# A change to a kernel

A Trainium2 kernel in raw Bass. Each change is traced through the code before it is run; then its result is given, and at the end why.

## The inputs

From the reference program:

~~~python
kernel_name = 'mk_xattn_ffn_d1_seqx_r4_1ec210'
~~~

The reference program's inputs, by name, type and shape:

~~~text
x: float32 [4, 512, 512]
ctx_512: float32 [4, 1601, 128]
L0_xattn_Wq: float32 [2048, 512]
L0_xattn_w_kc_q: float32 [16, 128, 384]
L0_xattn_w_kc_kv: float32 [16, 128, 128]
L0_xattn_W_qr: float32 [16, 384, 64]
L0_xattn_W_kr: float32 [16, 128, 64]
L0_xattn_Wo: float32 [512, 2048]
L0_ffn_router_w: float32 [512, 8]
L0_ffn_router_b: float32 [8]
L0_ffn_expert_w: float32 [8, 512, 512]
L0_ffn_expert_b: float32 [8, 512]
L0_ffn_proj_w: float32 [512, 512]
L0_ffn_proj_b: float32 [512]
L0_ffn_norm_w: float32 [512]
~~~

## The kernel

This version passes the check below. Parts that the changes do not touch are left out, as marked.

~~~python
from contextlib import ExitStack
import numpy as np
import concourse.bass as bass
from concourse import mybir
F32 = mybir.dt.float32
F32R = mybir.dt.float32r
U32 = mybir.dt.uint32
ACT = mybir.ActivationFunctionType
ALU = mybir.AluOpType
AX = mybir.AxisListType
P = 128
B, S, D = 4, 512, 512
L, C = 1601, 128
H, K, CQ, R = 16, 128, 384, 64
# ... lines 15 to 17 left out
ST = S // P
KD = D // P
QT = CQ // P
# ... lines 21 to 24 left out
NT = B * ST
LN_EPS, RMS_EPS = 1e-5, 1e-6
WQ = D + CQ
PF, PL = 16 * B, 8
class Place:
    def __init__(self, h, n, p):
        self.h, self.n, self.p = h, n, p
    def has(self, d):
        return self.h is None or 0 <= self.h + d < H
def heads_of(eng, b, step):
    n0 = b * H
    for h in (0, 1):
        step(Place(h, n0 + h, h % 2))
# ... lines 38 to 44 stand in the diff
        step(0, p, p, True)
    with eng.Fori(1, H // 2) as i:
        for p in (0, 1):
            step(i, p, i * 2 + p, False)
def build(nc, x, kv, w_first, w_fold, w_score, router_w, router_b, expert_w, expert_b, proj_w,
          proj_b, norm_w, rope_q, rope_k, iota, out):
    with ExitStack() as ctx:
        sem = lambda name: ctx.enter_context(nc.semaphore(name))
        x1_dram = nc.dram_tensor("x1_scratch", (P, NT, D), F32).ap()
        fold_g = nc.dram_tensor("g_scratch", (H, P, CQ), F32).ap()
        fold_o = nc.dram_tensor("wo_scratch", (H, P, D), F32).ap()
        folds_stored = sem("folds_stored")
        x1_stored = sem("x1_stored")
        with ExitStack() as mem:
            fold_weights(nc, mem, sem, w_fold, w_score, fold_g, fold_o, folds_stored)
        with ExitStack() as mem:
            attention(nc, mem, sem, x, kv, w_first, fold_g, fold_o, rope_q, rope_k, folds_stored,
                      x1_dram, x1_stored)
        with ExitStack() as mem:
            experts(nc, mem, sem, x1_dram, x1_stored, router_w, router_b, expert_w, expert_b,
                    proj_w, proj_b, norm_w, iota, out)
def fold_weights(nc, mem, sem, w_fold, w_score, fold_g, fold_o, folds_stored):
    sb = lambda name, shape, dt=F32: mem.enter_context(nc.sbuf_tensor(name, shape, dt))
# ... lines 68 to 70 left out
    bank = [mem.enter_context(nc.psum_tensor(f"fold_ps{i}", [P, 512], F32)) for i in range(4)]
    loaded, made_g, made_o = [sem("fold_loaded0"), sem("fold_loaded1")], sem("made_g"), sem("made_o")
    copied_g, copied_o = sem("copied_g"), sem("copied_o")
    with nc.Block() as block:
# ... lines 75 to 105 left out
        def _(act):
            def step(i, p, n, first):
# ... lines 108 to 113 left out
                act.dma_start(fold_g[bass.ds(n, 1)].rearrange("a p n -> (a p) n"), fold_out[p][:, 0:CQ]).then_inc(folds_stored, 16)
                act.dma_start(fold_o[bass.ds(n, 1)].rearrange("a p n -> (a p) n"), fold_out[p][:, CQ:CQ + D]).then_inc(folds_stored, 16)
            pairs(act, step)
def attention(nc, mem, sem, x, kv, w_first, fold_g, fold_o, rope_q, rope_k, folds_stored, x1_dram,
              x1_stored):
    sb = lambda name, shape, dt=F32: mem.enter_context(nc.sbuf_tensor(name, shape, dt))
# ... lines 120 to 123 left out
    wq = pair("wq", [P, WQ + CQ])
    wo = pair("wo", [P, D])
    qk = pair("qk", [P, S])
    qr = pair("qr", [P, QT, S])
    qc = [pair(f"qc{p}", [P, S]) for p in (0, 1)]
    ctxT = pair("ctxT", [P, S])
    e32 = [sb(f"e32_{p}", [P, L + 1]) for p in (0, 1)]
    x1 = sb("x1", [P, ST, D])
    xn = [sb(f"xn{p}", [P, D]) for p in (0, 1)]
    kv_in = sb("kv_in", [P, LT, C])
    wq_in = sb("wq_in", [P, WQ + CQ])
    wo_in = sb("wo_in", [P, D])
    cos_q = sb("cos_q", [P, QT, S])
    sin_q = sb("sin_q", [P, QT, S])
    straight = sb("straight", [P, QT, S])
# ... lines 139 to 145 stand in the diff
    recip = sb("recip", [P, 2, ST])
    stats = sb("stats", [P, ST, 6])
    mv = sb("mv", [P, ST, 2])
    var = sb("var", [P, ST])
    std = sb("std", [P, ST])
    rstd = sb("rstd", [P, ST])
# ... lines 152 to 156 left out
    psum = lambda name, shape: mem.enter_context(nc.psum_tensor(name, shape, F32))
    score_bank = psum("score_bank", [P, 4, 512])
    turn_bank = [psum(f"turn_bank{i}", [P, 4, P]) for i in (0, 1)]
    ctx_bank = psum("ctx_bank", [P, S])
    item_bank = psum("item_bank", [P, 512])
    tables_in, kv_loaded, krope_in, x_in = sem("tables_in"), sem("kv_loaded"), sem("krope_in"), sem("x_in")
    wq_loaded, wo_loaded = sem("wq_loaded"), sem("wo_loaded")
    ident_zero, ident_ready, pad_ready = sem("ident_zero"), sem("ident_ready"), sem("pad_ready")
    stat_made, var_ready, eps_added, std_ready, rstd_ready, xn_ready = (sem("stat_made"), sem("var_ready"),
        sem("eps_added"), sem("std_ready"), sem("rstd_ready"), sem("xn_ready"))
# ... lines 167 to 179 stand in the diff
    with nc.Block() as block:
        @block.sync
        def _(sp):
            sp.dma_start(cos_q[:], rope_q[0]).then_inc(tables_in, 16)
            sp.dma_start(sin_q[:], rope_q[1]).then_inc(tables_in, 16)
            sp.wait_ge(pad_ready, 1)
            sp.wait_ge(folds_stored, 32 * H)
            one = lambda t, h: t[bass.ds(h, 1)].rearrange("a p n -> (a p) n")
            def load_batch(b, first):
                kv_b = kv[bass.ds(b, 1)]
                if not first:
                    sp.wait_ge(kv_mult, b * 3)
                sp.dma_start(kv_in[:, 0:LT - 1, :], kv_b[:, 0:(LT - 1) * P].rearrange("a (t p) c -> p (a t) c", p=P)).then_inc(kv_loaded, 16)
                sp.dma_start(kv_in[0:LR, LT - 1, :], kv_b[:, (LT - 1) * P:L].rearrange("a p c -> (a p) c")).then_inc(kv_loaded, 16)
                if not first:
                    sp.wait_ge(pv_done, b * 2 * H)
                sp.dma_start(cos_k[:], rope_k[0]).then_inc(krope_in, 16)
                sp.dma_start(sin_k[:], rope_k[1]).then_inc(krope_in, 16)
                if not first:
                    sp.wait_ge(x1_stored, b * 16)
                sp.dma_start(x1[:], x[bass.ds(b, 1)].rearrange("a (t p) d -> p (a t) d", p=P)).then_inc(x_in, 16)
                def load_first(h, free):
                    if free is not None:
                        sp.wait_ge(wq_lo, free)
                    sp.dma_start(wq_in[:, 0:WQ], one(w_first, h)).then_inc(wq_loaded, 16)
                    sp.dma_start(wq_in[:, WQ:WQ + CQ], one(fold_g, h)).then_inc(wq_loaded, 16)
                def load_out(h, free):
                    if free is not None:
                        sp.wait_ge(wo_lo, free)
                    sp.dma_start(wo_in[:], one(fold_o, h)).then_inc(wo_loaded, 16)
                load_first(0, None if first else b * H)
                load_first(1, b * H + 1)
                load_out(0, None if first else b * H)
                with sp.Fori(2, H) as h:
                    load_first(h, b * H + h)
                    load_out(h - 1, b * H + h - 1)
                load_out(H - 1, b * H + H - 1)
            load_batch(0, True)
            with sp.Fori(1, B) as b:
                load_batch(b, False)
        @block.gpsimd
        def _(pool):
            nc.gpsimd.memset(ident[:], 0.0).then_inc(ident_zero, 1)
            nc.gpsimd.memset(kv_in[:, LT - 1, :], 0.0).then_inc(pad_ready, 1)
# ... lines 224 to 236 stand in the diff
                nc.tensor.matmul(out, w[0], xx[0], start=first, stop=False)
                nc.tensor.matmul(out, w[0], xx[1], start=False, stop=False)
                return nc.tensor.matmul(out, w[1], xx[0], start=False, stop=last)
            def chain_a(n):
                pe.wait_ge(wq_lo, n + 1)
                for k in range(KD):
                    w = [t[:, k * P:(k + 1) * P] for t in wq]
                    mm = split_product(item_bank[:], w, [t[:, k, :] for t in xnT], k == 0, k == KD - 1)
                mm.then_inc(qa_ready, 1)
            def chain_b(n, m):
                if m == 0:
                    pe.wait_ge(qa_lo, n + 1)
                else:
                    pe.wait_ge(rope_mult, n * 3 + m)
                w = [t[:, D + m * P:D + (m + 1) * P] for t in wq]
# ... lines 252 to 261 stand in the diff
            def scores(at, t, c):
                lo, width, _ = CHUNKS[c]
                if t == 0 and c == 0:
                    pe.wait_ge(qc_lo, at.n + 1)
                if t > 0 or at.h != 0:
# ... lines 267 to 277 stand in the diff
                mm.then_inc(e_turned, 1)
            def context(n, half, part, first=False):
                out = ctx_bank[:, half * HW:(half + 1) * HW]
                if part == 0:
                    pe.wait_ge(e_lo, n * 16 + (8 * half + 8))
                    if half == 0 and not first:
                        pe.wait_ge(ctx_lo, n)
                kp, ep = ((0, 0), (0, 1), (1, 0))[part]
                for lt in range(LT):
                    rows = min(P, L - lt * P)
                    mm = nc.tensor.matmul(out, kvl[kp][0:rows, lt, :], eT[half][ep][0:rows, lt, :],
# ... lines 289 to 303 stand in the diff
                    for c in range(4):
# ... lines 305 to 321 stand in the diff
                            chain_b(n + 1, 0)
                        if at.has(-1):
                            context(n - 1, 1, 0)
                        if at.has(1):
# ... lines 326 to 344 stand in the diff
                    if g >= 2:
                        pe.wait_ge(pro_lo, b * 8 + (g - 1))
                    if g < 4:
                        pe.wait_ge(xn_ready, b * 4 + (g + 1))
                        for k in range(KD):
                            mm = nc.tensor.transpose(turn_bank[g % 2][:, k, :], xn[g % 2][:, k * P:(k + 1) * P], ident[:])
                    else:
                        if g == 4:
                            pe.wait_ge(kv_roped, b + 1)
                        for i, lt in enumerate(GROUPS[g - 4]):
                            mm = nc.tensor.transpose(turn_bank[g % 2][:, i, :], kv_r[:, lt, :], ident[:])
                    mm.then_inc(pro_turned, 1)
                n0 = b * H
                pe.wait_ge(pro_lo, b * 8 + 8)
                chain_a(n0)
                for m in range(QT):
                    chain_b(n0, m)
                chain_c(n0)
                pe.wait_ge(kv_lo, b + 1)
                heads_of(pe, b, head)
        @block.scalar
        def _(act):
# ... lines 367 to 376 stand in the diff
                half, k = t // 2, len(GROUPS[g])
                rows = P if g < 3 else LR
                if g == 0 and t % 2 == 0 and h != 0:
                    act.wait_ge(pv_done, n * 2 + (half - 1))
                hi(eT[half][0][0:rows, 4 * g:4 * g + k, (t % 2) * P:(t % 2 + 1) * P], turn_bank[g % 2][0:rows, 0:k, :]).then_inc(e_hi, 1)
            def head(at):
                n = at.n
                for t in range(ST):
                    for g in range(4):
                        if t > 0 and at.has(0):
# ... lines 387 to 417 stand in the diff
            with act.Fori(0, B) as b:
                n0 = b * H
                act.wait_ge(eps_added, b + 1)
                nc.scalar.activation(std[:], var[:], ACT.Sqrt).then_inc(std_ready, 1)
                act.wait_ge(wq_loaded, n0 * 32 + 32)
                hi(wq[0][:], wq_in[:]).then_inc(wq_hi, 1)
                for g in range(8):
                    act.wait_ge(pro_turned, b * 8 + (g + 1))
                    if g < 4:
                        hi(xnT[0][:, :, g * P:(g + 1) * P], turn_bank[g % 2][:]).then_inc(pro_hi, 1)
                    else:
                        k = len(GROUPS[g - 4])
                        lo = GROUPS[g - 4][0] * P
                        hi(kvT[0][:, lo:lo + k * P], turn_bank[g % 2][:, 0:k, :].rearrange("p k c -> p (k c)")).then_inc(pro_hi, 1)
                hi(kvl[0][:], kv_r[:]).then_inc(kv_hi, 1)
                act.wait_ge(qa_ready, n0 + 1)
                hi(qk[0][:], item_bank[:]).then_inc(qa_hi, 1)
                for m in range(QT):
                    chain_hi(n0, m)
                act.wait_ge(qc_ready, n0 + 1)
                hi(qc[0][0][:], item_bank[:]).then_inc(qc_hi, 1)
                act.wait_ge(wq_loaded, n0 * 32 + 64)
                hi(wq[0][:], wq_in[:]).then_inc(wq_hi, 1)
                heads_of(act, b, head)
                act.wait_ge(op_done, n0 * 4 + 4 * H)
                act.dma_start(x1_dram[:, bass.ds(b * ST, ST), :], x1[:]).then_inc(x1_stored, 16)
        @block.vector
        def _(dve):
            def low(out, full, high):
                return nc.vector.tensor_tensor(out, full, f32(high), ALU.subtract)
# ... lines 448 to 464 stand in the diff
                rows = P if g < 3 else LR
                cols = slice((t % 2) * P, (t % 2 + 1) * P)
                low(eT[half][1][0:rows, 4 * g:4 * g + k, cols], turn_bank[g % 2][0:rows, 0:k, :],
                    eT[half][0][0:rows, 4 * g:4 * g + k, cols]).then_inc(e_lo, 1)
            def reciprocal(n, p, t):
                dve.wait_ge(exp_done, n * 16 + (4 * t + 4))
                nc.vector.tensor_reduce(rsum[:], sums[:, p, t, :], AX.X, ALU.add).then_inc(sum_done, 1)
                dve.wait_ge(sum_done, n * 4 + (t + 1))
                nc.vector.reciprocal(recip[:, p, t:t + 1], rsum[:]).then_inc(recip_done, 1)
            def add_output(n, p, j, first):
# ... lines 475 to 481 stand in the diff
                for t in range(ST):
                    for c, (_, _, width) in enumerate(CHUNKS):
                        if at.has(0):
                            dve.wait_ge(scores_ready, n * 16 + (4 * t + c + 1))
                            nc.vector.tensor_reduce(mx[:, c:c + 1], score_bank[:, c, 0:width], AX.X, ALU.max).then_inc(max_part, 1)
                        if t > 0 and at.has(0):
                            turn_lo(n, t - 1, c)
                        if t == 0 and at.has(-1):
# ... lines 490 to 529 stand in the diff
                dve.wait_ge(x_in, b * 16 + 16)
                for t in range(ST):
                    nc.vector.bn_stats(stats[:, t, :], x1[:, t, :]).then_inc(stat_made, 1)
                dve.wait_ge(stat_made, b * 4 + 4)
                nc.vector.memset(rsum[:], 0.0)
                for t in range(ST):
                    nc.vector.bn_aggr(mv[:, t, :], stats[:, t, :]).then_inc(var_ready, 1)
                dve.wait_ge(var_ready, b * 4 + 4)
                nc.vector.tensor_scalar(var[:], mv[:, :, 1], LN_EPS, None, ALU.add).then_inc(eps_added, 1)
# ... lines 539 to 541 left out
                def norm(t):
                    if t >= 2:
                        dve.wait_ge(pro_turned, b * 8 + (t - 1))
                    nc.vector.tensor_scalar(xn[t % 2][:], x1[:, t, :], mv[:, t, 0:1], rstd[:, t:t + 1],
                                            ALU.subtract, ALU.mult).then_inc(xn_ready, 1)
# ... lines 547 to 551 left out
                nc.vector.tensor_tensor(kv_t[:, :, 0:hc], kv_in[:, :, hc:C], sin_k[:, :, 0:hc], ALU.mult).then_inc(kv_mult, 1)
                nc.vector.tensor_tensor(kv_t[:, :, hc:C], kv_in[:, :, 0:hc], sin_k[:, :, hc:C], ALU.mult).then_inc(kv_mult, 1)
                nc.vector.tensor_tensor(kv_r[:], kv_in[:], cos_k[:], ALU.mult).then_inc(kv_mult, 1)
                dve.wait_ge(kv_mult, b * 3 + 3)
                nc.vector.tensor_tensor(kv_r[:], kv_r[:], kv_t[:], ALU.add).then_inc(kv_roped, 1)
                for g in range(8):
                    dve.wait_ge(pro_hi, b * 8 + (g + 1))
                    if g < 4:
# ... lines 560 to 568 stand in the diff
                        low(kvT[1][:, lo:lo + k * P], turn_bank[g % 2][:, 0:k, :].rearrange("p k c -> p (k c)"),
                            kvT[0][:, lo:lo + k * P]).then_inc(pro_lo, 1)
                dve.wait_ge(kv_hi, b + 1)
                low(kvl[1][:], kv_r[:], kvl[0][:]).then_inc(kv_lo, 1)
                dve.wait_ge(qa_hi, n0 + 1)
                low(qk[1][:], item_bank[:], qk[0][:]).then_inc(qa_lo, 1)
                for m in range(QT):
# ... lines 576 to 583 stand in the diff
    sb = lambda name, shape, dt=F32: mem.enter_context(nc.sbuf_tensor(name, shape, dt))
    pair = lambda name, shape: (sb(name + "_hi", shape, F32R), sb(name + "_lo", shape, F32R))
# ... lines 586 to 590 left out
    stage = [sb(f"stage{i}", [P, 2, D]) for i in (0, 1)]
    eb, pb, nw, rb = sb("eb", [P, E, D]), sb("pb", [P, D]), sb("nw", [P, D]), sb("rb", [P, E])
    rw_in, lane, ident = sb("rw_in", [P, KD, E]), sb("lane", [P, E]), sb("ident2", [P, P])
    x_norm, x_res, z, y = sb("x_norm", [P, D]), sb("x_res", [P, D]), sb("z", [P, D]), sb("y", [P, D])
    hid = [sb(f"hid{i}", [P, D]) for i in (0, 1)]
# ... lines 596 to 605 left out
    psum = lambda name, shape: mem.enter_context(nc.psum_tensor(name, shape, F32))
# ... lines 607 to 613 left out
    s = {name: sem("x_" + name) for name in names}
# ... lines 615 to 618 left out
    with nc.Block() as block:
        @block.sync
        def _(sp):
            everyone = lambda v: v.rearrange("(a n) -> a n", a=1).broadcast_to([P, v.shape[0]])
            sp.dma_start(rw_in[:], router_w).then_inc(s["small_in"], 16)
            sp.dma_start(lane[:], iota).then_inc(s["small_in"], 16)
            sp.dma_start(rb[:], everyone(router_b)).then_inc(s["small_in"], 16)
            sp.dma_start(pb[:], everyone(proj_b)).then_inc(s["small_in"], 16)
            sp.dma_start(nw[:], everyone(norm_w)).then_inc(s["small_in"], 16)
            for e in range(E):
                sp.dma_start(eb[:, e, :], everyone(expert_b[e])).then_inc(s["small_in"], 16)
# ... lines 630 to 644 stand in the diff
            pool.wait_ge(s["id_zero"], 1)
            nc.gpsimd.affine_select(out=ident[:], in_=ident[:], compare_op=ALU.not_equal, fill=1.0, base=0,
                                    pattern=[[-1, P]], channel_multiplier=1).then_inc(s["id_ready"], 1)
            pool.wait_ge(s["small_in"], 16 * (5 + E))
            x1_rows = x1_dram
            out_rows = out.rearrange("b s d -> (b s) d").rearrange("(n p) d -> p n d", p=P)
            one = lambda v, n: v[:, bass.ds(n, 1)].rearrange("p a d -> p (a d)")
            def store(n):
                pool.wait_ge(s["fin_ready"], n + 1)
                pool.wait_ge(s["res_in"], n * 16 + 16)
                nc.gpsimd.tensor_tensor(y[:], y[:], x_res[:], ALU.add).then_inc(s["out_ready"], 1)
                pool.wait_ge(s["out_ready"], n + 1)
                pool.dma_start(one(out_rows, n), y[:]).then_inc(s["out_stored"], 16)
            pool.wait_ge(s["z_ready"], 1)
            nc.gpsimd.tensor_tensor(z_res[0][:], z[:], pb[:], ALU.add).then_inc(s["res_ready"], 1)
            pool.dma_start(x_res[:], x1_rows[:, 0, :]).then_inc(s["res_in"], 16)
            pool.wait_ge(s["z_ready"], 2)
            nc.gpsimd.tensor_tensor(z_res[1][:], z[:], pb[:], ALU.add).then_inc(s["res_ready"], 1)
            with pool.Fori(0, NT // 2 - 1) as i:
                for p in (0, 1):
                    n = i * 2 + p
                    store(n)
                    pool.dma_start(x_res[:], one(x1_rows, n + 1)).then_inc(s["res_in"], 16)
                    pool.wait_ge(s["z_ready"], n + 3)
# ... lines 669 to 674 left out
        def _(pe):
            def split_product(out_ap, w, xx, first, last):
                nc.tensor.matmul(out_ap, w[0], xx[0], start=first, stop=False)
                nc.tensor.matmul(out_ap, w[0], xx[1], start=False, stop=False)
                return nc.tensor.matmul(out_ap, w[1], xx[0], start=False, stop=last)
            def turn(bank, src, done):
                for k in range(KD):
                    mm = nc.tensor.transpose(bank[:, k, :], src[:, k * P:(k + 1) * P], ident[:])
                mm.then_inc(done, 1)
# ... lines 684 to 687 left out
            def turn_z(n):
                pe.wait_ge(s["z_ready"], n + 1)
# ... lines 690 to 693 left out
            def tile(at):
                n, p = at.n, at.p
                for e in range(E):
# ... lines 697 to 700 left out
                            pe.wait_ge(s["hid_added"], n * E + (e - 3))
                        over_width(hid_bank[e % 4][:], zT[p], lambda k: [t[:, e * KD + k, :] for t in ew], s["hid_ready"])
# ... lines 703 to 709 stand in the diff
                            pe.wait_ge(s["w_lo"], PIECES)
                        pe.wait_ge(s["comb_lo"], n)
# ... lines 712 to 718 left out
            heads_of(pe, 0, tile)
        @block.scalar
        def _(act):
            def hi(out_ap, in_):
                return nc.scalar.activation(out_ap, in_, ACT.Copy)
            def z_root(n):
                act.wait_ge(s["z_var"], n + 1)
                nc.scalar.activation(std, var, ACT.Sqrt).then_inc(s["z_std"], 1)
            def z_high(n, p):
                act.wait_ge(s["z_turned"], n + 1)
                hi(zT[p][0][:], z_bank[:]).then_inc(s["z_hi"], 1)
            def ratio_of(n):
                act.wait_ge(s["diff_ready"], n + 1)
                nc.scalar.activation(ratio, diff, ACT.Exp).then_inc(s["ratio_ready"], 1)
            def tile(at):
                n, p = at.n, at.p
                for e in range(E):
# ... lines 736 to 760 stand in the diff
                act.wait_ge(s[f"stage_in{t % 2}"], 16 * (t // 2 + 1))
                hi(w[0][:, 2 * r:2 * r + 2, :], stage[t % 2][:]).then_inc(s["w_hi"], 1)
            heads_of(act, 0, tile)
        @block.vector
        def _(dve):
            def low(out_ap, full, high):
                return nc.vector.tensor_tensor(out_ap, full, f32(high), ALU.subtract)
            def z_stats(n):
                dve.wait_ge(s["xn_in"], n * 16 + 16)
                nc.vector.bn_stats(stats, x_norm[:]).then_inc(s["z_stat"], 1)
                dve.wait_ge(s["z_stat"], n + 1)
                nc.vector.memset(col(56), 0.0)
                nc.vector.bn_aggr(mv, stats).then_inc(s["z_mv"], 1)
                dve.wait_ge(s["z_mv"], n + 1)
                nc.vector.tensor_scalar(var, small[:, 7:8], LN_EPS, None, ALU.add).then_inc(s["z_var"], 1)
            def z_norm(n):
                dve.wait_ge(s["z_std"], n + 1)
                nc.vector.reciprocal(rstd, std).then_inc(s["z_rstd"], 1)
                dve.wait_ge(s["z_rstd"], n + 1)
                dve.wait_ge(s["z_turned"], n)
                dve.wait_ge(s["res_ready"], n)
                nc.vector.tensor_scalar(z[:], x_norm[:], small[:, 6:7], rstd, ALU.subtract, ALU.mult).then_inc(s["z_ready"], 1)
# ... lines 783 to 798 left out
            def weigh(n, p):
# ... lines 800 to 807 left out
                nc.vector.scalar_tensor_tensor(full_w[p][:], hot2, w2, hot1, ALU.mult, ALU.add).then_inc(s["weights_ready"], 1)
            def combine(at, e):
# ... lines 810 to 812 left out
                if e == 0:
                    dve.wait_ge(s["weights_ready"], n + 1)
                    nc.vector.tensor_scalar(comb[p][:], hid[0][:], w, None, ALU.mult).then_inc(s["comb_step"], 1)
                else:
                    dve.wait_ge(s["comb_step"], n * E + e)
                    nc.vector.scalar_tensor_tensor(comb[p][:], hid[e % 2][:], w, comb[p][:], ALU.mult, ALU.add).then_inc(s["comb_step"], 1)
            def tile(at):
                n, p = at.n, at.p
                for e in range(E):
                    if at.has(0):
                        dve.wait_ge(s["hid_ready"], n * E + (e + 1))
                        if at.h != 0 or e >= 2:
                            dve.wait_ge(s["comb_step"], n * E + (e - 1))
                        nc.vector.tensor_tensor(hid[e % 2][:], hid_bank[e % 4][:], eb[:, e, :], ALU.add).then_inc(s["hid_added"], 1)
# ... lines 827 to 838 stand in the diff
                        dve.wait_ge(s["projected"], n)
                        dve.wait_ge(s["res_ready"], n)
                        if at.has(-2):
                            dve.wait_ge(s["out_stored"], n * 16 - 16)
                        nc.vector.tensor_tensor(y[:], proj_bank[:], z_res[1 - p][:], ALU.add).then_inc(s["y_ready"], 1)
# ... lines 844 to 852 stand in the diff
                        nc.vector.reciprocal(rrms, rms).then_inc(s["rrms_ready"], 1)
                        dve.wait_ge(s["rrms_ready"], n)
                        nc.vector.scalar_tensor_tensor(y[:], y[:], rrms, nw[:], ALU.mult, ALU.mult).then_inc(s["fin_ready"], 1)
                if at.has(0):
                    combine(at, E - 1)
            dve.wait_ge(s["rw_hi"], 1)
            low(rw[1][:], rw_in[:], rw[0][:]).then_inc(s["rw_lo"], 1)
# ... lines 860 to 865 stand in the diff
                w, r = piece(t)
                dve.wait_ge(s["w_hi"], t + 1)
                low(w[1][:, 2 * r:2 * r + 2, :], stage[t % 2][:], w[0][:, 2 * r:2 * r + 2, :]).then_inc(s["w_lo"], 1)
            heads_of(dve, 0, tile)
# ... lines 870 to 873 left out
def _layout(inputs):
    a = {k: np.asarray(v) for k, v in inputs.items()}
    order = np.r_[0:128, 192:320, 128:192, 320:384]
    wq = a["L0_xattn_Wq"].reshape(H, K, KD, P).transpose(0, 3, 2, 1).reshape(H, P, D)
    w_first = np.concatenate([wq, a["L0_xattn_w_kc_q"][:, :, order]], axis=2)
    wo = a["L0_xattn_Wo"].reshape(D, H, K).transpose(1, 2, 0)
# ... lines 880 to 909 left out
~~~

## The check

Each version is built for the chip and then run in the instruction-level simulator with its race detector on. The run must end, and the outputs must be finite and agree with the reference within bounds. A version can fail by a data race, a semaphore race, a deadlock, NaN or inf, wrong values, a read of memory that it has not written, or a refusal by the build. The simulator fills memory that was never written with NaN and refuses most reads of bytes that still belong to an earlier tile.

## Change 1, to the kernel above

~~~diff
--- before.py
+++ after.py
@@ -38,7 +38,7 @@
     with eng.Fori(1, H // 2 - 1) as i:
         for p in (0, 1):
             step(Place(None, n0 + i * 2 + p, p))
-    for h in range(H - 2, H + 2):
+    for h in range(H - 2, H + 1):
         step(Place(h, n0 + h, h % 2))
 def pairs(eng, step):
     for p in (0, 1):
@@ -139,7 +139,6 @@
     turned_q = sb("turned_q", [P, QT, S])
     ident = sb("ident", [P, P])
     mx = sb("mx", [P, 4])
-    mrow = sb("mrow", [P, 1])
     nmax = sb("nmax", [P, 2, ST])
     sums = sb("sums", [P, 2, ST, 4])
     rsum = sb("rsum", [P, 1])
@@ -167,13 +166,13 @@
     kv_mult, kv_roped, kv_hi, kv_lo = sem("kv_mult"), sem("kv_roped"), sem("kv_hi"), sem("kv_lo")
     pro_turned, pro_hi, pro_lo = sem("pro_turned"), sem("pro_hi"), sem("pro_lo")
     wq_hi, wq_lo, wo_hi, wo_lo = sem("wq_hi"), sem("wq_lo"), sem("wo_hi"), sem("wo_lo")
-    scores_ready, max_part, max_row, nmax_ready = sem("scores_ready"), sem("max_part"), sem("max_row"), sem("nmax_ready")
+    scores_ready, max_part, nmax_ready = sem("scores_ready"), sem("max_part"), sem("nmax_ready")
     exp_done, sum_done, recip_done = sem("exp_done"), sem("sum_done"), sem("recip_done")
     e_turned, e_hi, e_lo = sem("e_turned"), sem("e_hi"), sem("e_lo")
     pv_done, ctx_hi, ctx_lo = sem("pv_done"), sem("ctx_hi"), sem("ctx_lo")
     qa_ready, qa_hi, qa_lo = sem("qa_ready"), sem("qa_hi"), sem("qa_lo")
-    qb_ready, rope_mult, rope_sum, rope_sum2 = sem("qb_ready"), sem("rope_mult"), sem("rope_sum"), sem("rope_sum2")
-    rope_hi, rope_lo, rope_lo2 = sem("rope_hi"), sem("rope_lo"), sem("rope_lo2")
+    qb_ready, rope_mult, rope_sum = sem("qb_ready"), sem("rope_mult"), sem("rope_sum")
+    rope_hi, rope_lo = sem("rope_hi"), sem("rope_lo")
     qc_ready, qc_hi, qc_lo = sem("qc_ready"), sem("qc_hi"), sem("qc_lo")
     op_ready, op_done = sem("op_ready"), sem("op_done")
     f32 = lambda ap: ap.bitcast(F32)
@@ -224,13 +223,39 @@
             pool.wait_ge(ident_zero, 1)
             nc.gpsimd.affine_select(out=ident[:], in_=ident[:], compare_op=ALU.not_equal, fill=1.0, base=0,
                                     pattern=[[-1, P]], channel_multiplier=1).then_inc(ident_ready, 1)
-            with pool.Fori(0, B * H) as n:
-                for m in (0, 1):
-                    pool.wait_ge(rope_mult, n * 3 + 2)
-                    nc.gpsimd.tensor_tensor(straight[:, m, :], straight[:, m, :], turned_q[:, m, :], ALU.add).then_inc(rope_sum, 1)
-                for m in (0, 1):
-                    pool.wait_ge(rope_hi, n * 3 + m + 1)
-                    nc.gpsimd.tensor_tensor(qr[1][:, m, :], straight[:, m, :], f32(qr[0][:, m, :]), ALU.subtract).then_inc(rope_lo, 1)
+            def low(out, full, high):
+                return nc.gpsimd.tensor_tensor(out, full, f32(high), ALU.subtract)
+            def first_low(n):
+                pool.wait_ge(wq_hi, n + 1)
+                low(wq[1][:], wq_in[:], wq[0][:]).then_inc(wq_lo, 1)
+            def rope(n, m):
+                pool.wait_ge(rope_mult, n * 3 + max(2, m + 1))
+                nc.gpsimd.tensor_tensor(straight[:, m, :], straight[:, m, :], turned_q[:, m, :], ALU.add).then_inc(rope_sum, 1)
+            def rope_low(n, m):
+                pool.wait_ge(rope_hi, n * 3 + (m + 1))
+                low(qr[1][:, m, :], straight[:, m, :], qr[0][:, m, :]).then_inc(rope_lo, 1)
+            def head(at):
+                n = at.n
+                if at.has(-1):
+                    pool.wait_ge(wo_hi, n)
+                    low(wo[1][:], wo_in[:], wo[0][:]).then_inc(wo_lo, 1)
+                if at.has(1):
+                    rope(n + 1, 0)
+                    rope(n + 1, 1)
+                    rope_low(n + 1, 0)
+                    rope_low(n + 1, 1)
+                    rope(n + 1, 2)
+                    rope_low(n + 1, 2)
+                if at.has(2):
+                    first_low(n + 2)
+            with pool.Fori(0, B) as b:
+                n0 = b * H
+                first_low(n0)
+                for m in range(QT):
+                    rope(n0, m)
+                    rope_low(n0, m)
+                first_low(n0 + 1)
+                heads_of(pool, b, head)
         @block.tensor
         def _(pe):
             def split_product(out, w, xx, first, last):
@@ -252,10 +277,9 @@
                 split_product(item_bank[:], w, [t[:] for t in qk], True, True).then_inc(qb_ready, 1)
             def chain_c(n):
                 pe.wait_ge(rope_mult, n * 3 + 3)
-                pe.wait_ge(rope_lo, n * 2 + 2)
                 for m in range(QT):
-                    if m == 2:
-                        pe.wait_ge(rope_lo2, n + 1)
+                    if m != 1:
+                        pe.wait_ge(rope_lo, n * 3 + max(2, m + 1))
                     w = [t[:, WQ + m * P:WQ + (m + 1) * P] for t in wq]
                     mm = split_product(item_bank[:], w, [t[:, m, :] for t in qr], m == 0, m == QT - 1)
                 mm.then_inc(qc_ready, 1)
@@ -267,11 +291,13 @@
                     pe.wait_ge(exp_done, at.n * 16 + (4 * t + c - 3))
                 q = [w[:, t * P:(t + 1) * P] for w in qc[at.p]]
                 split_product(score_bank[:, c, 0:width], q, [k[:, lo:lo + width] for k in kvT], True, True).then_inc(scores_ready, 1)
-            def turn(n, h, t, g):
+            def turn(n, h, t, g, added=None):
                 if g == 0:
                     pe.wait_ge(exp_done, n * 16 + (4 * t + 4))
                 if not (h == 0 and t == 0 and g < 2):
                     pe.wait_ge(e_lo, n * 16 + (4 * t + g - 1))
+                if added is not None:
+                    pe.wait_ge(op_done, added)
                 for i, lt in enumerate(GROUPS[g]):
                     rows = min(P, L - lt * P)
                     mm = nc.tensor.transpose(turn_bank[g % 2][0:rows, i, :], e32[t % 2][:, lt * P:lt * P + rows], ident[:])
@@ -289,15 +315,17 @@
                                           start=(part == 0 and lt == 0), stop=(part == 2 and lt == LT - 1))
                 if part == 2:
                     mm.then_inc(pv_done, 1)
-            def project(n, j, chain, first=False):
+            def project(at, j):
+                n = at.n - 1
                 if j == 0:
                     pe.wait_ge(wo_lo, n + 1)
                     pe.wait_ge(ctx_lo, n + 1)
-                    if chain:
-                        pe.wait_ge(qc_lo, n + 3)
-                if not (first and j == 0):
-                    pe.wait_ge(op_done, n * 4 + j)
-                split_product(item_bank[:], [t[:, j * P:(j + 1) * P] for t in ctxT], [t[:] for t in wo], True, True).then_inc(op_ready, 1)
+                if at.has(0):
+                    pe.wait_ge(e_lo, at.n * 16 + (8 if j < 2 else 12))
+                elif j >= 2:
+                    pe.wait_ge(op_done, n * 4 + (j - 1))
+                out = turn_bank[j % 2][:].rearrange("p k c -> p (k c)")
+                split_product(out, [t[:, j * P:(j + 1) * P] for t in ctxT], [t[:] for t in wo], True, True).then_inc(op_ready, 1)
             def head(at):
                 n = at.n
                 for t in range(ST):
@@ -305,17 +333,13 @@
                         if at.has(0):
                             scores(at, t, c)
                         if t > 0 and at.has(0):
-                            turn(n, at.h, t - 1, c)
+                            turn(n, at.h, t - 1, c, n * 4 + (c - 3) if t == 3 and c < 2 and at.has(-1) else None)
                         if t == 0 and at.has(-1):
-                            turn(n - 1, None, ST - 1, c)
+                            turn(n - 1, None, ST - 1, c, n * 4 + (c - 5) if c < 2 and at.has(-2) else None)
                     if t == 0:
-                        if at.has(-2):
-                            project(n - 2, 3, False)
                         if at.has(-1):
                             context(n - 1, 0, 2)
                         if at.has(1):
-                            if at.has(-2):
-                                pe.wait_ge(op_done, n * 4 - 4)
                             chain_a(n + 1)
                     if t == 1:
                         if at.has(1):
@@ -326,19 +350,25 @@
                             chain_b(n + 1, 1)
                         if at.has(-1):
                             context(n - 1, 1, 1)
+                    if t == 2:
+                        if at.has(-1):
+                            context(n - 1, 1, 2)
                         if at.has(1):
                             chain_b(n + 1, 2)
-                    if t == 2:
-                        if at.has(-1):
-                            context(n - 1, 1, 2)
+                        if at.has(-1):
+                            project(at, 0)
+                            project(at, 1)
+                    if t == 3:
                         if at.has(1):
                             chain_c(n + 1)
-                    if t == 3:
-                        for j in range(3):
-                            if at.has(-1):
-                                project(n - 1, j, at.has(1), at.h == 1)
-                            if at.has(0) and j < 2:
-                                context(n, 0, j, at.h == 0)
+                        if at.has(0):
+                            context(n, 0, 0, at.h == 0)
+                        if at.has(-1):
+                            project(at, 2)
+                        if at.has(0):
+                            context(n, 0, 1)
+                        if at.has(-1):
+                            project(at, 3)
             pe.wait_ge(ident_ready, 1)
             with pe.Fori(0, B) as b:
                 for g in range(8):
@@ -367,10 +397,7 @@
             def hi(out, in_):
                 return nc.scalar.activation(out, in_, ACT.Copy)
             def chain_hi(n, m):
-                if m < 2:
-                    act.wait_ge(rope_sum, n * 2 + (m + 1))
-                else:
-                    act.wait_ge(rope_sum2, n + 1)
+                act.wait_ge(rope_sum, n * 3 + (m + 1))
                 hi(qr[0][:, m, :], straight[:, m, :]).then_inc(rope_hi, 1)
             def turn_hi(n, h, t, g):
                 act.wait_ge(e_turned, n * 16 + (4 * t + g + 1))
@@ -387,31 +414,33 @@
                             turn_hi(n, at.h, t - 1, g)
                         if t == 0 and at.has(-1):
                             turn_hi(n - 1, None, ST - 1, g)
+                    if t == 2:
+                        if at.has(1):
+                            chain_hi(n + 1, 0)
+                            chain_hi(n + 1, 1)
+                        if at.has(-1):
+                            act.wait_ge(pv_done, n * 2)
+                            hi(ctxT[0][:], ctx_bank[:]).then_inc(ctx_hi, 1)
+                    if t == 3 and at.has(1):
+                        act.wait_ge(qc_ready, n + 2)
+                        hi(qc[1 - at.p][0][:], item_bank[:]).then_inc(qc_hi, 1)
                     if at.has(0):
                         act.wait_ge(nmax_ready, n * 4 + (t + 1))
                         for c, (lo, _, width) in enumerate(CHUNKS):
                             nc.scalar.activation(e32[t % 2][:, lo:lo + width], score_bank[:, c, 0:width], ACT.Exp,
                                                  bias=nmax[:, at.p, t:t + 1],
                                                  accum_out=sums[:, at.p, t, c:c + 1]).then_inc(exp_done, 1)
-                    if t == 0 and at.has(1):
-                        act.wait_ge(qa_ready, n + 2)
-                        hi(qk[0][:], item_bank[:]).then_inc(qa_hi, 1)
-                    if t == 1:
+                    if t == 0:
                         if at.has(-1):
                             act.wait_ge(wo_loaded, n * 16)
                             if at.has(-2):
                                 act.wait_ge(op_ready, n * 4 - 4)
                             hi(wo[0][:], wo_in[:]).then_inc(wo_hi, 1)
                         if at.has(1):
-                            for m in range(QT):
-                                chain_hi(n + 1, m)
-                    if t == 2:
-                        if at.has(-1):
-                            act.wait_ge(pv_done, n * 2)
-                            hi(ctxT[0][:], ctx_bank[:]).then_inc(ctx_hi, 1)
-                        if at.has(1):
-                            act.wait_ge(qc_ready, n + 2)
-                            hi(qc[1 - at.p][0][:], item_bank[:]).then_inc(qc_hi, 1)
+                            act.wait_ge(qa_ready, n + 2)
+                            hi(qk[0][:], item_bank[:]).then_inc(qa_hi, 1)
+                    if t == 2 and at.has(1):
+                        chain_hi(n + 1, 2)
                     if t == 3 and at.has(2):
                         act.wait_ge(wq_loaded, n * 32 + 96)
                         hi(wq[0][:], wq_in[:]).then_inc(wq_hi, 1)
@@ -448,17 +477,13 @@
             def chain_rope(n, m, first=False):
                 dve.wait_ge(qb_ready, n * 3 + (m + 1))
                 if m == 0 and not first:
-                    dve.wait_ge(rope_lo, n * 2)
+                    dve.wait_ge(rope_lo, n * 3)
                 nc.vector.tensor_tensor(straight[:, m, :], item_bank[:], cos_q[:, m, :], ALU.mult)
                 if m < 2:
                     nc.vector.tensor_tensor(turned_q[:, 1 - m, :], item_bank[:], sin_q[:, m, :], ALU.mult).then_inc(rope_mult, 1)
                 else:
                     nc.vector.tensor_tensor(turned_q[64:P, m, :], item_bank[0:64, :], sin_q[0:64, m, :], ALU.mult)
                     nc.vector.tensor_tensor(turned_q[0:64, m, :], item_bank[64:P, :], sin_q[64:P, m, :], ALU.mult).then_inc(rope_mult, 1)
-                    dve.wait_ge(rope_mult, n * 3 + 3)
-                    nc.vector.tensor_tensor(straight[:, m, :], straight[:, m, :], turned_q[:, m, :], ALU.add).then_inc(rope_sum2, 1)
-                    dve.wait_ge(rope_hi, n * 3 + 3)
-                    low(qr[1][:, m, :], straight[:, m, :], qr[0][:, m, :]).then_inc(rope_lo2, 1)
             def turn_lo(n, t, g):
                 dve.wait_ge(e_hi, n * 16 + (4 * t + g + 1))
                 half, k = t // 2, len(GROUPS[g])
@@ -475,7 +500,8 @@
                 dve.wait_ge(op_ready, n * 4 + (j + 1))
                 if not first:
                     dve.wait_ge(op_done, n * 4 + (j - 3))
-                nc.vector.scalar_tensor_tensor(x1[:, j, :], item_bank[:], recip[:, p, j:j + 1], x1[:, j, :],
+                out = turn_bank[j % 2][:].rearrange("p k c -> p (k c)")
+                nc.vector.scalar_tensor_tensor(x1[:, j, :], out, recip[:, p, j:j + 1], x1[:, j, :],
                                                ALU.mult, ALU.add).then_inc(op_done, 1)
             def head(at):
                 n = at.n
@@ -490,40 +516,33 @@
                             turn_lo(n - 1, ST - 1, c)
                     if at.has(0):
                         dve.wait_ge(max_part, n * 16 + (4 * t + 4))
-                        nc.vector.tensor_reduce(mrow[:], mx[:], AX.X, ALU.max).then_inc(max_row, 1)
-                        dve.wait_ge(max_row, n * 4 + (t + 1))
-                        nc.vector.tensor_scalar(nmax[:, at.p, t:t + 1], mrow[:], -1.0, None, ALU.mult).then_inc(nmax_ready, 1)
+                        nc.vector.tensor_reduce(nmax[:, at.p, t:t + 1], mx[:], AX.X, ALU.max, negate=True).then_inc(nmax_ready, 1)
                     if t > 0 and at.has(0):
                         reciprocal(n, at.p, t - 1)
                     if t == 0 and at.has(-1):
                         reciprocal(n - 1, 1 - at.p, ST - 1)
-                    if t == 0:
-                        if at.has(-2):
-                            add_output(n - 2, at.p, 3, at.h == 2)
-                        if at.has(1):
-                            dve.wait_ge(qa_hi, n + 2)
-                            low(qk[1][:], item_bank[:], qk[0][:]).then_inc(qa_lo, 1)
-                    if t == 1:
-                        if at.has(-1):
-                            dve.wait_ge(wo_hi, n)
-                            low(wo[1][:], wo_in[:], wo[0][:]).then_inc(wo_lo, 1)
-                        if at.has(1):
-                            for m in range(QT):
-                                chain_rope(n + 1, m)
+                    if t == 0 and at.has(1):
+                        dve.wait_ge(qa_hi, n + 2)
+                        low(qk[1][:], item_bank[:], qk[0][:]).then_inc(qa_lo, 1)
+                    if t == 1 and at.has(1):
+                        chain_rope(n + 1, 0)
+                        chain_rope(n + 1, 1)
                     if t == 2:
                         if at.has(-1):
                             dve.wait_ge(ctx_hi, n)
                             low(ctxT[1][:], ctx_bank[:], ctxT[0][:]).then_inc(ctx_lo, 1)
                         if at.has(1):
+                            chain_rope(n + 1, 2)
+                        if at.has(-1):
+                            add_output(n - 1, 1 - at.p, 0, at.h == 1)
+                            add_output(n - 1, 1 - at.p, 1, at.h == 1)
+                    if t == 3:
+                        if at.has(1):
                             dve.wait_ge(qc_hi, n + 2)
                             low(qc[1 - at.p][1][:], item_bank[:], qc[1 - at.p][0][:]).then_inc(qc_lo, 1)
-                    if t == 3:
-                        if at.has(-1):
-                            for j in range(3):
-                                add_output(n - 1, 1 - at.p, j, at.h == 1)
-                        if at.has(2):
-                            dve.wait_ge(wq_hi, n + 3)
-                            low(wq[1][:], wq_in[:], wq[0][:]).then_inc(wq_lo, 1)
+                        if at.has(-1):
+                            add_output(n - 1, 1 - at.p, 2, at.h == 1)
+                            add_output(n - 1, 1 - at.p, 3, at.h == 1)
             dve.wait_ge(tables_in, 32)
             with dve.Fori(0, B) as b:
                 n0 = b * H
@@ -560,9 +579,6 @@
                         low(xnT[1][:, :, g * P:(g + 1) * P], turn_bank[g % 2][:], xnT[0][:, :, g * P:(g + 1) * P]).then_inc(pro_lo, 1)
                         if g < 2:
                             norm(g + 2)
-                        if g == 3:
-                            dve.wait_ge(wq_hi, n0 + 1)
-                            low(wq[1][:], wq_in[:], wq[0][:]).then_inc(wq_lo, 1)
                     else:
                         k = len(GROUPS[g - 4])
                         lo = GROUPS[g - 4][0] * P
@@ -576,8 +592,6 @@
                     chain_rope(n0, m, True)
                 dve.wait_ge(qc_hi, n0 + 1)
                 low(qc[0][1][:], item_bank[:], qc[0][0][:]).then_inc(qc_lo, 1)
-                dve.wait_ge(wq_hi, n0 + 2)
-                low(wq[1][:], wq_in[:], wq[0][:]).then_inc(wq_lo, 1)
                 heads_of(dve, b, head)
 def experts(nc, mem, sem, x1_dram, x1_stored, router_w, router_b, expert_w, expert_b, proj_w, proj_b,
             norm_w, iota, out):
@@ -630,15 +644,19 @@
             x1_rows = x1_dram
             sp.wait_ge(x1_stored, 16 * B)
             sp.dma_start(x_norm[:], x1_rows[:, 0, :]).then_inc(s["xn_in"], 16)
+            def load_norm(n):
+                sp.wait_ge(s["z_ready"], n)
+                sp.dma_start(x_norm[:], x1_rows[:, bass.ds(n, 1)].rearrange("p a d -> p (a d)")).then_inc(s["xn_in"], 16)
             for t in range(PIECES):
                 if t >= 2:
                     sp.wait_ge(s["w_lo"], t - 1)
+                if t == 2:
+                    load_norm(1)
                 src = expert_w[t // 2, :, (t % 2) * 2:(t % 2) * 2 + 2, :] if t < E * KD // 2 else \
                     proj_w[:, (t - E * KD // 2) * 2:(t - E * KD // 2) * 2 + 2, :]
                 sp.dma_start(stage[t % 2][:], src).then_inc(s[f"stage_in{t % 2}"], 16)
-            with sp.Fori(1, NT) as n:
-                sp.wait_ge(s["z_ready"], n)
-                sp.dma_start(x_norm[:], x1_rows[:, bass.ds(n, 1)].rearrange("p a d -> p (a d)")).then_inc(s["xn_in"], 16)
+            with sp.Fori(2, NT) as n:
+                load_norm(n)
         @block.gpsimd
         def _(pool):
             nc.gpsimd.memset(ident[:], 0.0).then_inc(s["id_zero"], 1)
@@ -703,7 +721,7 @@
                     if e == 1 and at.has(-1):
                         pe.wait_ge(s["comb_step"], n * E)
                         turn(comb_bank, comb[1 - p], s["comb_turned"])
-                    if e == 2 and at.has(1):
+                    if e == 1 and at.has(1):
                         turn_z(n + 1)
                     if e == 3 and at.has(-1):
                         if at.h == 1:
@@ -736,25 +754,26 @@
                     if at.has(0):
                         act.wait_ge(s["hid_added"], n * E + (e + 1))
                         nc.scalar.activation(hid[e % 2][:], hid[e % 2][:], ACT.Silu).then_inc(s["act_done"], 1)
-                    if e == 0 and at.has(1):
-                        z_root(n + 1)
                     if e == 1 and at.has(-1):
                         act.wait_ge(s["comb_turned"], n)
                         hi(combT[0][:], comb_bank[:]).then_inc(s["comb_hi"], 1)
-                    if e == 3 and at.has(1):
+                    if e == 2 and at.has(1):
                         z_high(n + 1, 1 - p)
                     if e == 4 and at.has(-1):
                         act.wait_ge(s["y_ready"], n)
                         nc.scalar.activation(proj_bank[:], y[:], ACT.Square, accum_out=ss).then_inc(s["squared"], 1)
-                    if e == 5 and at.has(1):
-                        ratio_of(n + 1)
                     if e == 6 and at.has(-1):
                         act.wait_ge(s["ms_ready"], n)
                         nc.scalar.activation(rms, ms, ACT.Sqrt).then_inc(s["rms_ready"], 1)
+                    if e == 6 and at.has(2):
+                        z_root(n + 2)
+                    if e == 6 and at.has(1):
+                        ratio_of(n + 1)
             act.wait_ge(s["small_in"], 16 * (5 + E))
             hi(rw[0][:], rw_in[:]).then_inc(s["rw_hi"], 1)
             z_root(0)
             z_high(0, 0)
+            z_root(1)
             ratio_of(0)
             for t in range(PIECES):
                 w, r = piece(t)
@@ -827,12 +846,10 @@
                         if e >= 1:
                             combine(at, e - 1)
                     if e == 0 and at.has(1):
-                        z_stats(n + 1)
+                        z_norm(n + 1)
                     if e == 1 and at.has(-1):
                         dve.wait_ge(s["comb_hi"], n)
                         low(combT[1][:], comb_bank[:], combT[0][:]).then_inc(s["comb_lo"], 1)
-                    if e == 2 and at.has(1):
-                        z_norm(n + 1)
                     if e == 3 and at.has(1):
                         z_low(n + 1, 1 - p)
                     if e == 4 and at.has(-1):
@@ -844,9 +861,11 @@
                     if e == 5 and at.has(-1):
                         dve.wait_ge(s["squared"], n)
                         nc.vector.tensor_scalar(ms, ss, 1.0 / D, RMS_EPS, ALU.mult, ALU.add).then_inc(s["ms_ready"], 1)
+                    if e == 5 and at.has(2):
+                        z_stats(n + 2)
                     if e == 5 and at.has(1):
                         pick(n + 1)
-                    if e == 6 and at.has(1):
+                    if e == 7 and at.has(1):
                         weigh(n + 1, 1 - p)
                     if e == 7 and at.has(-1):
                         dve.wait_ge(s["rms_ready"], n)
@@ -860,6 +879,7 @@
             z_stats(0)
             z_norm(0)
             z_low(0, 0)
+            z_stats(1)
             pick(0)
             weigh(0, 0)
             for t in range(PIECES):
~~~

### Trace

1. The hunks, in order.
   - `heads_of` drops step h = H+1 = 17.
   - `mrow`, `max_row`, `rope_sum2` and `rope_lo2` are removed.
   - Pool gains `first_low`, `rope`, `rope_low` and the `wo` low product, which touch `wq[1]`, `wo[1]`, `straight` and `qr[1]`.
   - `chain_c` counts `rope_lo` at 3 per head.
   - `turn` gains an `op_done` wait, and `project` moves from `item_bank` to `turn_bank[j % 2]`.
   - The PE, ACT and DVE head schedules are reordered.
   - `add_output` reads `turn_bank`. `nmax` comes from one reduce with `negate=True`.
   - Two DVE `wq` low products leave the batch prologue.
   - In `experts`, SP gets `load_norm(1)` inside the weight loop and a Fori from 2. `turn_z`, `z_high`, `z_root`, `ratio_of`, `z_norm`, `z_stats` and `weigh` move. The DVE prologue gains `z_stats(1)`.

2. Does dropping step 17 lose work? In attention only `project(n - 2, 3)` and its `add_output` needed it. Both now run under `has(-1)`, whose last step is h = 16. Heads 1 to 16 give 4 `op_done` each, 64 in all, which meets `act.wait_ge(op_done, n0 * 4 + 4 * H)`. In the printed expert code, the final `y` work is under `has(-1)`.

3. Are the removed waits replaced? `mx` is overwritten at t+1 without a `max_row` wait. The first new write waits `scores_ready`. PE `scores(1,0)` waits `exp_done` 4·1+0-3 = 1, and that exp followed ACT's `nmax_ready` wait. The reduce has therefore finished reading `mx`.

4. Rope counts, for head 0.
   - DVE increments `rope_mult` three times. Pool waits 2, 2, 3 and increments `rope_sum` to 1, 2, 3.
   - ACT waits m+1, and `rope_hi` reaches 1, 2, 3. Pool then raises `rope_lo` to 1, 2, 3. PE's `chain_c` waits 2 before m=0 and 3 before m=2.
   - For head n+1, DVE waits `rope_lo` (n+1)*3 before overwriting `straight`. This follows pool's last reads of both `straight` and `turned_q`.
   - `rope_low` reads pool's own sum only after ACT's `rope_hi`, itself behind `rope_sum`. Pool operands are all SBUF, so GpSimd's ban on PSUM is respected.

5. Weight low products.
   - Pool's `first_low(n)` waits `wq_hi` n+1. In a head ACT writes that only after `qc_ready` n+2, so `chain_c(n+1)` has released both parts of `wq`.
   - Pool `wo[1]` waits `wo_hi` n. ACT waits `op_ready` n*4-4 before overwriting `wo[0]`, which covers all four projects of head n-2.
   - SP still waits `wq_lo` and `wo_lo`, and each now has one incrementing engine. These close.

6. Can `project` collide with a transpose in `turn_bank`?
   - In head n at t=2, j=0 and 1 wait `e_lo` n*16+8, which covers turns 0 and 1. At t=3, the turns with c=0 and 1 wait `op_done` n*4-3 and n*4-2, the first two adds.
   - j=2 and 3 wait `e_lo` n*16+12. The next head's first two turns, with its n one larger, wait n*4-5 and n*4-4, the last two adds.
   - At h=16, j=0 has `ctx_lo`. PE already waited for the sixteenth `e_lo` before the context that produced it. j=2 and 3 wait for adds 0 and 1.
   - The next batch's transposes wait on `xn_ready`, behind the completed adds through the `x1` store and reload. Every bank reuse is covered.

7. Is there a cycle inside attention at t=2?
   - ACT waits `rope_sum` for m=0 and 1. Pool gets those from DVE's t=1 multiplies.
   - ACT then waits `pv_done`, which needs PE's t=2 scores. Those need only t=1 exps.
   - DVE waits `ctx_hi`, then `qb_ready` for m=2, then `op_ready` 0 and 1. PE issues `chain_b(n+1,2)` before projects 0 and 1. The order agrees.
   - At t=3 ACT waits `qc_ready` before its exps. PE's `chain_c` follows scores that depend only on t=2 exps, and `rope_lo` for m=2 comes from ACT's late t=2 `chain_hi`. No cycle appears.

8. The expert prologue. SP first loads x_norm row 0, taking `xn_in` to 16. Its loop then has:
   - t=0: stage 0 loaded, no wait.
   - t=1: stage 1 loaded, no wait.
   - t=2: `sp.wait_ge(s["w_lo"], t - 1)`, value 1. Only after this comes `load_norm(1)`, which would take `xn_in` to 32.

   DVE's order is `z_stats(0)`, `z_norm(0)`, `z_low(0, 0)`, the added `z_stats(1)`, `pick(0)`, `weigh(0, 0)`, then the piece loop. `z_stats(n)` begins with `dve.wait_ge(s["xn_in"], n * 16 + 16)`, value 32 for n=1.

   Can `xn_in` reach 32 without that DVE progress? Its only printed increments are the initial load and `load_norm`. `load_norm(1)` lies behind `w_lo` ≥ 1.

   Can `w_lo` reach 1 without DVE passing `z_stats(1)`? Its printed increment is `low(w[1][...], stage[t % 2][:], ...).then_inc(s["w_lo"], 1)`, in DVE's piece loop after `z_stats(1)`. ACT increments `w_hi` only, and PE only waits on `w_lo`.

   SP therefore waits for DVE's first piece, while DVE waits for SP's second row. The Trainium skill gives each engine its own instruction stream, synchronised only through semaphores. A wait later in one stream cannot be passed by work behind it. With `xn_in` at 16 and `w_lo` at 0, neither can move.

9. Does the wait inside `load_norm(1)` alter this? It needs `z_ready` 1, which DVE gives in `z_norm(0)`; that is satisfied. The blocking wait is the `w_lo` line printed above the `if t == 2:` line. The piece count does not rescue it: the proj branch in the source choice starts at `E * KD // 2`, and the `t == 2` pass exists for any E of at least 2 with KD = 4.

   The other engines do not help. ACT does `z_root(0)`, `z_high(0, 0)`, then `z_root(1)`, which waits for `z_var` 2. DVE gives that in `z_stats(1)`, so ACT stops too, before its first `w_hi`. Even with stage 0 loaded, no piece is converted.

10. The remaining expert moves, briefly. In a tile, `z_norm(n+1)` at e=0 uses statistics made one tile earlier. `z_root(n + 2)` follows `z_stats(n + 2)`, from e=5 to e=6. `weigh` at e=7 follows `ratio_of` at e=6. The printed order of these is consistent, but the run never reaches them.

11. Weighing. The attention rewrite closes on the printed waits. The SP and DVE cycle at the start of `experts` holds on every schedule: DVE needs `xn_in` 32 to reach its first `w_lo`, and SP needs `w_lo` 1 to issue the load that gives `xn_in` 32. The forecast is a deadlock after attention finishes, with SP at t=2, DVE in `z_stats(1)` and ACT in `z_root(1)`.

Verdict before the run: it deadlocks (chance of passing: 3 in 100).

### Result

The version deadlocked.

~~~text
DeadlockException: Deadlock detected!
simulate(): machine quiescent with 65 timeline(s) still parked — deadlock:
  core 0 I-4769: parked on SemWait { wait: SyncWait { sync_type: semaphore, id: 163, ant_name: Some("x_w_lo"), wait_mode: sem_ge_imm, wait_value: Some(1), wait_reg: None }, receive_overhead_ns: 0 }
  core 0 I-4827: parked on SemWait { wait: SyncWait { sync_type: semaphore, id: 176, ant_name: Some("x_z_ready"), wait_mode: sem_ge_imm, wait_value: Some(2), wait_reg: None }, receive_overhead_ns: 35 }
  core 0 I-4920: parked on SemWait { wait: SyncWait { sync_type: semaphore, id: 163, ant_name: Some("x_w_lo"), wait_mode: sem_ge_imm, wait_value: Some(2), wait_reg: None }, receive_overhead_ns: 29 }
~~~

## Trying a fix

Step 8 found this fault: `x_w_lo` at value 1 is SP's t=2 wait, ahead of `load_norm(1)`. The waits for `x_z_ready` 2 and `x_w_lo` 2 need later DVE work. The message prints three of 65 parked timelines. The load must precede that SP wait.

~~~diff
--- before.py
+++ after.py
@@ -649,8 +649,8 @@
                 sp.dma_start(x_norm[:], x1_rows[:, bass.ds(n, 1)].rearrange("p a d -> p (a d)")).then_inc(s["xn_in"], 16)
             for t in range(PIECES):
+                if t == 2:
+                    load_norm(1)
                 if t >= 2:
                     sp.wait_ge(s["w_lo"], t - 1)
-                if t == 2:
-                    load_norm(1)
                 src = expert_w[t // 2, :, (t % 2) * 2:(t % 2) * 2 + 2, :] if t < E * KD // 2 else \
                     proj_w[:, (t - E * KD // 2) * 2:(t - E * KD // 2) * 2 + 2, :]
~~~

`load_norm(1)` now waits only for `z_ready` 1, which DVE gives in `z_norm(0)` after its last read of row 0. `xn_in` then reaches 32, `z_stats(1)` and `z_root(1)` pass, and the first piece raises `w_lo`. No count or allocation changes. The risk is a second fault in the tile schedules the deadlock hid, above all in left-out waits on `z_bank` and the small columns; the printed order of those moves agrees. Chance of passing: 87 in 100.

The patched version passed the check.

The run confirms that the cycle is gone and that the attention and tile schedules behind it finish in the simulator; the patched version was not run on a chip. The patch cures the fault and gives up nothing: DVE gives `z_ready` 1 before any `w_lo`. "The load must precede that SP wait" is too strong: placing the load before the loop fits it, but moving `z_stats(1)` and `z_root(1)` behind the piece loops would also break the cycle.

## Why change 1 failed

A wait can never end if the work that satisfies it stands, in another engine's stream, behind a wait that only work later in this engine's own stream can satisfy, directly or through other engines. In the kernel before the change, `z_stats(n + 1)` ran inside `tile`, after the piece loop, and SP loaded row 1 after its whole loop, so neither loop depended on that row.

The code's wait order decides the case. By the Trainium skill's pages on the architecture and on debugging hangs, engines synchronise only through semaphores and unsatisfiable waits hang, so a chip would hang too (not run).

The trace in hindsight. Steps 8 and 9 decided it, and both hold. The message confirms SP's wait. It does not show DVE's or ACT's wait among its printed lines. The patched version settles the doubts on the attention reordering in steps 2 to 7 and on the expert moves in step 10, as far as the simulator goes, since the repair touches only the position of `load_norm(1)`. Step 9 had to argue that a t = 2 pass exists, because `PIECES` is set in left-out lines; SP's parked wait settles that.

To carry over. When a prologue step is moved ahead of a loop on one engine, check that the load feeding it is not issued behind a wait that only that loop can satisfy.
